# A change to a kernel

A Trainium2 kernel in raw Bass. Each change is traced through the code before it is run; then its result is given, and at the end why.

## The inputs

From the reference program:

~~~python
kernel_name = 'mk_seq_postln_d2_jaxref_r8_6c1e16'
~~~

The reference program's inputs, by name, type and shape:

~~~text
L0_attn_x: float32 [4, 512, 512]
L0_attn_A_log: float32 [512, 16]
L0_attn_D: float32 [512]
L0_attn_x_proj_w: float32 [48, 512]
L0_attn_dt_proj_w: float32 [512, 16]
L0_attn_dt_proj_b: float32 [512]
L0_ffn_router_w: float32 [512, 16]
L0_ffn_router_b: float32 [16]
L0_ffn_router_bias: float32 [16]
L0_ffn_ew1: float32 [16, 512, 128]
L0_ffn_eb1: float32 [16, 128]
L0_ffn_ew2: float32 [16, 512, 128]
L0_ffn_eb2: float32 [16, 128]
L0_ffn_ew3: float32 [16, 128, 512]
L0_ffn_eb3: float32 [16, 512]
L0_ffn_sw1: float32 [512, 256]
L0_ffn_sb1: float32 [256]
L0_ffn_sw2: float32 [512, 256]
L0_ffn_sb2: float32 [256]
L0_ffn_sw3: float32 [256, 512]
L0_ffn_sb3: float32 [512]
L1_attn_w_q: float32 [512, 512]
L1_attn_w_k: float32 [512, 512]
L1_attn_w_v: float32 [512, 512]
L1_attn_w_o: float32 [512, 512]
L1_ffn_w1: float32 [1792, 512]
L1_ffn_w1_scale: float32 [14, 4]
L1_ffn_w3: float32 [1792, 512]
L1_ffn_w3_scale: float32 [14, 4]
L1_ffn_w2: float32 [512, 1792]
L1_ffn_w2_scale: float32 [4, 14]
~~~

## The kernel

This version passes the check below. Parts that the changes do not touch are left out, as marked.

~~~python
from contextlib import ExitStack
import numpy as np
import concourse.bass as bass
from concourse import mybir
F32 = mybir.dt.float32
F32R = mybir.dt.float32r
ALU = mybir.AluOpType
ACT = mybir.ActivationFunctionType
AX = mybir.AxisListType
P = 128
BATCH, SEQ, DIM = 4, 512, 512
TOK = BATCH * SEQ
KC = DIM // P
TILES = TOK // P
NB = 512
BLOCKS = TOK // NB
PER_BLOCK = NB // P
STATE, RANK = 16, 16
EXPERTS, GROUPS, INTER = 16, 4, 128
MLPS = EXPERTS + 2
TOP = 2
SORTED = TOP * TILES + EXPERTS - 1
WUP = 2 * KC * INTER
WN = WUP + DIM
HEADS, DK = 32, 16
GHEADS = P // DK
UNITS = BATCH * KC
VPAD = 32
# ... lines 29 to 31 left out
EPS = 1e-5
FP8_MAX = 448.0
# ... lines 34 to 36 left out
        self.eng, self.sem, self.base, self.n = eng, sem, 0, 0
# ... lines 38 to 52 left out
        def _(pool):
            first = numbers[0]
            for n, after in zip(numbers, numbers[1:] + [None]):
                if after != n + 1:
                    pool.sem_clear(range(first, n + 1))
                    first = after
def scoped(nc, ctx, tag, reused=False, side=None):
    sems = []
    if reused:
        ctx.callback(clear, nc, sems)
    def sb(name, shape, dt=F32):
        return ctx.enter_context(nc.sbuf_tensor(f"{tag}_{name}", shape, dt, side=side))
    def ps(name, shape):
        return ctx.enter_context(nc.psum_tensor(f"{tag}_{name}", shape, F32))
    def sem(name):
        sems.append(ctx.enter_context(nc.semaphore(f"{tag}_{name}")))
        return sems[-1]
    return sb, ps, sem
# ... lines 71 to 75 left out
        sb, _, sem = scoped(nc, ctx, tag)
# ... lines 77 to 87 left out
def three(pe, out, lh, ll, rh, rl, first, last):
    pe.matmul(out, lh, rh, start=first, stop=False)
    pe.matmul(out, lh, rl, start=False, stop=False)
    return pe.matmul(out, ll, rh, start=False, stop=last)
def ssm(nc, a, g):
    with ExitStack() as ctx:
        sb, ps, sem = scoped(nc, ctx, "ssm", reused=True)
# ... lines 95 to 98 left out
        RING = 4
        STEPS = BATCH * STATE
# ... lines 101 to 139 left out
        dbx0_ready, dbx_ready, h_ready, hc_ready, hp_ready = sem("dbx0_ready"), sem("dbx_ready"), sem("h_ready"), sem("hc_ready"), sem("hp_ready")
        y_own, y_pool, y_read = sem("y_own"), sem("y_pool"), sem("y_read")
        da_ready, c_ready, skip_ready = sem("da_ready"), sem("c_ready"), sem("skip_ready")
        block = ctx.enter_context(nc.Block())
# ... lines 144 to 569 left out
PAIR = 2 * EXPERTS
def normalise_and_score(nc, a, g):
    with ExitStack() as ctx:
        sb, ps, sem = scoped(nc, ctx, "ln1", reused=True)
        RING, LAG = 4, 2
        stats = sb("stats", [P, TILES, 6])
        mv = sb("mv", [P, TILES, 2])
        std = sb("std", [P, TILES])
        rstd = sb("rstd", [P, TILES])
        eps = sb("eps", [P, 1])
# ... lines 580 to 585 left out
        pt = [ps(f"pt{k}", [P, KC, P]) for k in range(2)]
        plT = ps("plT", [P, NB])
        turned, x_ready, x_turned, hi_ready, lo_ready = (sem("turned"), sem("x_ready"), sem("x_turned"), sem("hi_ready"),
                                                         sem("lo_ready"))
        stats_ready, var_ready, std_ready, rstd_ready, eps_ready = (sem("stats_ready"), sem("var_ready"), sem("std_ready"),
                                                                    sem("rstd_ready"), sem("eps_ready"))
# ... lines 592 to 595 left out
        block = ctx.enter_context(nc.Block())
        @block.sync
        def _(sp):
            sp.dma_start(router[:], a["router_w"].rearrange("(c p) e -> p c e", p=P)).then_inc(router_in, 16)
            for dst, name in ((g.router_b, "router_b"), (g.router_bias, "router_bias"), (g.order, "order")):
                sp.dma_start(dst[:], a[name].partition_broadcast(P)).then_inc(g.router_in, 16)
            for s in range(2):
                sp.dma_start(g.raw[s][:], a["w123"][EXPERTS + s]).then_inc(g.shared_in[s], 16)
            sp.wait_ge(b3_zero, 1)
            for k in range(3):
                sp.dma_start(b3[k * PAIR:k * PAIR + MLPS, :], a["b3"]).then_inc(b3_in, 16)
            sp.wait_ge(select_set, 3)
            sp.dma_start(g.select_dram, select[:]).then_inc(g.selected, 16)
            sp.wait_ge(g.selected, 16)
# ... lines 610 to 636 left out
        def _(pe):
# ... lines 638 to 643 left out
            def turn(m):
                pe.wait_ge(x_ready, m + 1)
                if m >= 2:
                    pe.wait_ge(lo_ready, m - 1)
                for c in range(KC):
                    mm = pe.transpose(pt[m % 2][:, c, :], g.X[:, m, c * P:(c + 1) * P], g.ident[:])
                mm.then_inc(x_turned, 1)
            def products(out, first, last, chunks):
                cols = slice(first * P, last * P)
# ... lines 653 to 691 left out
        def _(dve):
# ... lines 693 to 696 left out
            def variance(t):
                dve.wait_ge(stats_ready, t + 1)
                nc.vector.bn_aggr(mv[:, t, :], stats[:, t, :]).then_inc(var_ready, 1)
# ... lines 700 to 702 left out
            def centre(m):
                dve.wait_ge(rstd_ready, m + 1)
                nc.vector.tensor_scalar(g.X[:, m, :], pr[m % RING][:], mv[:, m, 0:1], rstd[:, m:m + 1], ALU.subtract,
                                        ALU.mult).then_inc(x_ready, 1)
            def low_part(m):
                dve.wait_ge(hi_ready, m + 1)
                cols = slice(m * P, (m + 1) * P)
# ... lines 710 to 746 left out
RAWS, XS, EARLY_X = 8, 5, 3
# ... lines 748 to 758 left out
def route_and_share(nc, a, g):
    with ExitStack() as ctx:
        sb, ps, sem = scoped(nc, ctx, "route", reused=True)
# ... lines 762 to 780 left out
        steps, before, tile_no = spare([P, TILES]), spare([P, EXPERTS, EXPERTS]), spare([P, SORTED])
# ... lines 782 to 790 left out
        hh = sb("hh", [P, 2, NB], F32R)
        hl = sb("hl", [P, 2, NB], F32R)
        pg = [ps(f"pg{k}", [P, NB]) for k in range(2)]
        pu = [ps(f"pu{k}", [P, NB]) for k in range(2)]
        py = [ps(f"py{k}", [P, DIM]) for k in range(PER_BLOCK - 1)] + [g.pl]
# ... lines 796 to 800 left out
        turned, gate_hi, gate_ready, dve_chain = sem("turned"), sem("gate_hi"), sem("gate_ready"), sem("dve_chain")
        scattered = g.scattered
        g_ready, u_ready, s_ready, hh_ready = sem("g_ready"), sem("u_ready"), sem("s_ready"), sem("hh_ready")
        h_ready, hl_ready, y_ready, y_added = sem("h_ready"), sem("hl_ready"), sem("y_ready"), sem("y_added")
        owned = sem("owned")
        STEPS = 2 * BLOCKS
        block = ctx.enter_context(nc.Block())
        @block.sync
        def _(sp):
            sp.dma_start(inner[:], a["inner"].partition_broadcast(P)).then_inc(loaded, 16)
            sp.dma_start(steps[:], a["steps"].partition_broadcast(P)).then_inc(loaded, 16)
            sp.dma_start(before[:], a["before"].partition_broadcast(P)).then_inc(loaded, 16)
            sp.dma_start(tile_no[:], a["tile_no"].partition_broadcast(P)).then_inc(loaded, 16)
            sp.wait_ge(scattered, 16 * TOP * TILES)
            for j in range(EARLY_X):
                load_sorted(sp, g, g.early_x[j], j)
            sp.wait_ge(owned, 1)
            sp.wait_ge(y_added, PER_BLOCK * BLOCKS)
            for j in EARLY_W:
                load_expert(nc, sp, a, g, j)
        @block.gpsimd
        def _(pool):
            nc.gpsimd.memset(ones[:], 1.0).then_inc(consts, 1)
            pool.wait_ge(consts, 1)
            nc.gpsimd.affine_select(out=upper[:], in_=ones[:], compare_op=ALU.is_gt, fill=0.0, base=0,
                                    pattern=[[1, P]], channel_multiplier=-1).then_inc(consts, 1)
# ... lines 827 to 832 stand in the diff
        @block.tensor
        def _(pe):
            def up(q):
                e, tb = q // BLOCKS, q % BLOCKS
                cols = slice(tb * NB, (tb + 1) * NB)
                if q >= 2:
                    pe.wait_ge(h_ready, q - 1)
                for out, at, ready in ((pg, 0, g_ready), (pu, KC * INTER, u_ready)):
                    for c in range(KC):
                        w = slice(at + c * INTER, at + (c + 1) * INTER)
                        mm = three(pe, out[q % 2][:], g.wh[e][:, w], g.wl[e][:, w], g.XH[:, c, cols],
                                   g.XL[:, c, cols], c == 0, c == KC - 1)
                    mm.then_inc(ready, 1)
            def down(q):
                e = q // BLOCKS
                pe.wait_ge(hl_ready, q + 1)
                for j in range(PER_BLOCK):
                    cols = slice(j * P, (j + 1) * P)
# ... lines 851 to 859 left out
            def turn_gates(b):
# ... lines 861 to 863 left out
                mm.then_inc(turned, 1)
# ... lines 865 to 889 left out
        def _(act):
            def weigh(q):
                act.wait_ge(g_ready, q + 1)
                if q >= 2:
                    act.wait_ge(h_ready, q - 1)
                nc.scalar.activation(silu[:, q % 2, :], pg[q % 2][:], ACT.Silu,
                                     bias=g.raw[q // BLOCKS][:, WN:WN + 1]).then_inc(s_ready, 1)
# ... lines 897 to 921 left out
        def _(dve):
# ... lines 923 to 934 left out
            def gate_low(n, b):
                cols = slice(b * NB, (b + 1) * NB)
# ... lines 937 to 941 left out
            def do(ins):
                own.step(ins)
                own.settle()
# ... lines 945 to 1031 left out
def sorted_experts(nc, a, g):
    with ExitStack() as ctx:
        sb, ps, sem = scoped(nc, ctx, "exp", reused=True)
# ... lines 1035 to 1044 left out
        pt = [ps(f"pt{k}", [P, KC, P]) for k in range(2)]
        pgu = [ps(f"pgu{k}", [P, NB]) for k in range(2)]
        pr = [ps(f"pr{k}", [P, NB]) for k in range(2)]
        py = [ps(f"py{k}", [P, DIM]) for k in range(2)]
        x_in, w_in = g.x_in, g.w_in
        y_stored = [sem(f"y_stored{k}") for k in range(YS)]
        x_turned, xh_ready, xl_ready = sem("x_turned"), sem("xh_ready"), sem("xl_ready")
        up_hi, up_lo = sem("up_hi"), sem("up_lo")
        gu_ready, gu_copied, gu_turned = sem("gu_ready"), sem("gu_copied"), sem("gu_turned")
        s_ready, h_ready = sem("s_ready"), sem("h_ready")
        y_ready, y_copied = sem("y_ready"), sem("y_copied")
        block = ctx.enter_context(nc.Block())
# ... lines 1057 to 1089 left out
        def _(pool):
            def up_weights_hi(j):
                arrived(pool, w_in, j)
                if j >= 2:
                    pool.wait_ge(gu_ready, j - 1)
                nc.gpsimd.tensor_scalar(g.wh[j % 2][:, 0:WUP], raw[j % RAWS][:, 0:WUP], 1.0, 0.0, ALU.mult,
                                        ALU.add).then_inc(up_hi, 1)
            steps([(0, up_weights_hi)])
        @block.tensor
        def _(pe):
            def turn(j):
                arrived(pe, x_in, j)
                if j >= 2:
                    pe.wait_ge(xl_ready, j - 1)
                for c in range(KC):
                    mm = pe.transpose(pt[j % 2][:, c, :], x[j % XS][:, c * P:(c + 1) * P], g.ident[:])
                mm.then_inc(x_turned, 1)
            def up(j):
                k = j % 2
                pe.wait_ge(xl_ready, j + 1)
                pe.wait_ge(up_lo, j + 1)
                if j >= 2:
                    pe.wait_ge(gu_copied, j - 1)
                both = [w[k][:, 0:WUP].rearrange("p (n c i) -> p c n i", n=2, c=KC) for w in (g.wh, g.wl)]
                out = pgu[k][:, 0:GU].rearrange("p (n i) -> p n i", n=2)
                for c in range(KC):
                    mm = three(pe, out, xh[k][:, c, :], xl[k][:, c, :], both[0][:, c], both[1][:, c], c == 0, c == KC - 1)
                mm.then_inc(gu_ready, 1)
# ... lines 1118 to 1133 left out
            def x_hi(j):
                act.wait_ge(x_turned, j + 1)
                if j >= 2:
                    act.wait_ge(gu_ready, j - 1)
                nc.scalar.activation(xh[j % 2][:], pt[j % 2][:], ACT.Copy).then_inc(xh_ready, 1)
# ... lines 1139 to 1156 left out
        def _(dve):
            def x_lo(j):
                dve.wait_ge(xh_ready, j + 1)
                nc.vector.tensor_tensor(xl[j % 2][:], pt[j % 2][:], xh[j % 2][:].bitcast(F32),
                                        ALU.subtract).then_inc(xl_ready, 1)
            def hidden(j):
                dve.wait_ge(s_ready, j + 1)
                if j >= 2:
                    dve.wait_ge(y_ready, j - 1)
                nc.vector.scalar_tensor_tensor(out=h[j % 2][:], in0=pr[j % 2][:, INTER:GU], scalar=raw[j % RAWS][:, WN + 1:WN + 2],
                                               in1=silu[j % 2][:], op0=ALU.add, op1=ALU.mult).then_inc(h_ready, 1)
            def up_weights_lo(j):
                dve.wait_ge(up_hi, j + 1)
                nc.vector.tensor_tensor(g.wl[j % 2][:, 0:WUP], raw[j % RAWS][:, 0:WUP], g.wh[j % 2][:, 0:WUP].bitcast(F32),
                                        ALU.subtract).then_inc(up_lo, 1)
            steps([(0, x_lo), (2, hidden), (0, up_weights_lo)])
SET = 4
PAIRS = SET // 2
# ... lines 1175 to 1195 left out
        for pair in range(PAIRS):
# ... lines 1197 to 1200 left out
    STEPS = 2 * QTILES
    def __init__(self, nc, ctx):
        sb, _, sem = scoped(nc, ctx, "early", side="right")
# ... lines 1204 to 1216 left out
        sb, ps, sem = scoped(nc, ctx, "proj")
# ... lines 1218 to 1221 left out
        stats = sb("stats", [P, TILES, 6])
        mv = sb("mv", [P, TILES, 2])
        std = sb("std", [P, TILES])
        rstd = sb("rstd", [P, TILES])
        eps = sb("eps", [P, 1])
# ... lines 1227 to 1230 left out
        wh = [sb(f"wh{k}", [P, KC, DIM], F32R) for k in range(3)]
        wl = [[t[:, k % PAIRS, :] for t in (f.qs[2], f.ks[2]) for k in range(PAIRS)]]
# ... lines 1233 to 1237 left out
        pt = [ps(f"pt{k}", [P, KC, P]) for k in range(2)]
        po = [ps(f"po{k}", [P, NB]) for k in range(4)]
# ... lines 1240 to 1243 left out
        w_hi, v_lo, w_lo, pads, product = sem("w_hi"), sem("v_lo"), sem("w_lo"), sem("pads"), sem("product")
        added, stats_ready, var_ready, std_ready = sem("added"), sem("stats_ready"), sem("var_ready"), sem("std_ready")
        eps_ready, rstd_ready, x_ready, x_turned = sem("eps_ready"), sem("rstd_ready"), sem("x_ready"), sem("x_turned")
        xh_ready, xl_ready = sem("xh_ready"), sem("xl_ready")
# ... lines 1248 to 1304 left out
        block = ctx.enter_context(nc.Block())
# ... lines 1306 to 1433 left out
            def root(t):
                if t < TILES:
                    act.wait_ge(var_ready, t + 1)
                    nc.scalar.activation(std[:, t:t + 1], mv[:, t, 1:2], ACT.Sqrt, bias=eps[:, 0:1]).then_inc(std_ready, 1)
            def x_hi(m):
                if 0 <= m < TILES:
                    act.wait_ge(x_turned, m + 1)
                    nc.scalar.activation(g.XH[:, :, m * P:(m + 1) * P], pt[m % 2][:], ACT.Copy).then_inc(xh_ready, 1)
# ... lines 1442 to 1501 left out
            def centre(m):
                dve.wait_ge(rstd_ready, m + 1)
                if KC <= m < 3 * KC:
                    dve.wait_ge(w_lo, KC * (m // KC))
                elif m >= 3 * KC:
                    dve.wait_ge(v_lo, KC)
                nc.vector.tensor_scalar(g.X[:, m, :], g.Y[:, m, :], mv[:, m, 0:1], rstd[:, m:m + 1], ALU.subtract,
                                        ALU.mult).then_inc(x_ready, 1)
# ... lines 1510 to 1517 left out
            def variance(t):
                dve.wait_ge(stats_ready, t + 1)
                nc.vector.bn_aggr(mv[:, t, :], stats[:, t, :]).then_inc(var_ready, 1)
# ... lines 1521 to 1565 left out
def attend(nc, a, g):
    with ExitStack() as ctx:
        sb, ps, sem = scoped(nc, ctx, "att")
        f = g.first
        SETS = BATCH * HEADS // SET
        RING = 5
        STEPS = QTILES
# ... lines 1573 to 1595 left out
        o_copied, o_turned, o_done = sem("o_copied"), sem("o_turned"), sem("o_done")
        block = ctx.enter_context(nc.Block())
# ... lines 1598 to 1621 left out
        def load_v(sp, w):
            b, cols = w // (HEADS // SET), w % (HEADS // SET) * SET * VPAD
# ... lines 1624 to 1669 left out
        def _(pool):
            g.pair_weights.split_wo(pool)
            g.pair_weights.first_split(pool)
        @block.tensor
        def _(pe):
# ... lines 1675 to 1684 left out
            def first(step, item):
                w, qt, pair, k = step // STEPS, step % STEPS, item // 2, item % 2
# ... lines 1687 to 1760 left out
        def _(act):
            def exps(step, pair):
# ... lines 1763 to 1766 left out
                nc.scalar.activation(prob[step % 2][:, js, :], p_second[second_place(step, pair) % 2][:], ACT.Exp,
                                     scale=DK ** -0.5).then_inc(exp_done, 1)
# ... lines 1769 to 1773 left out
            def copy_out(s):
                act.wait_ge(pv_done, STEPS * (s + 1))
                if s >= 2:
                    act.wait_ge(o_turned, s - 1)
                else:
                    act.wait_ge(f.stored[s], 32 * UNITS)
                nc.scalar.activation(o_sb[s % 2][:], p_out[:], ACT.Copy).then_inc(o_copied, 1)
# ... lines 1781 to 1791 left out
        def _(dve):
# ... lines 1793 to 1805 left out
            def minus_low(w):
                dve.wait_ge(minus_hi, turned_by(w))
                nc.vector.scalar_tensor_tensor(out=minus[w % 2][:, :, 1, :], in0=top[w % 2][:], scalar=-1.0,
                                               in1=minus[w % 2][:, :, 0, :].bitcast(F32), op0=ALU.mult,
                                               op1=ALU.subtract).then_inc(minus_lo, 1)
            def divide(s):
                dve.wait_ge(o_turned, s + 1)
# ... lines 1813 to 1818 left out
                nc.vector.reciprocal(rec[:].unsqueeze(3), o[:, :, :, DK:DK + 1]).then_inc(divided, 1)
# ... lines 1820 to 1822 left out
                dst = g.Y[:, tile:tile + PER_BLOCK, at:at + SET * DK].rearrange("p t (h d) -> p t h d", d=DK)
                nc.vector.tensor_tensor(dst, o[:, :, :, 0:DK], rec[:].unsqueeze(3).to_broadcast([P, STEPS, SET, DK]),
                                        ALU.mult).then_inc(o_done, 1)
            for step in range(TOTAL):
# ... lines 1827 to 1829 left out
                        maximum(step + LEAD, item)
                    if kt == 0 and item == 0 and EARLY_SETS <= s + 1 < SETS:
                        minus_high(s + 1)
                    if kt == 0 and item == 1 and EARLY_SETS <= s + 1 < SETS:
                        minus_low(s + 1)
# ... lines 1835 to 1958 stand in the diff
    WN = W13 + 2 * DIM
    PIECE = 512
    PIECES = WN // PIECE
    WO = KC * DIM
    def __init__(self, nc, ctx, a):
        sb, _, sem = scoped(nc, ctx, "pairs")
# ... lines 1965 to 1967 left out
        self.wh = [sb(f"wh{s}", [P, self.WN], F32R) for s in range(2)]
        self.wl = [sb(f"wl{s}", [P, self.WN], F32R) for s in range(2)]
        self.wo_raw, self.wo_hi, self.wo_lo = (w[:, 0:self.WO] for w in (self.raw, self.wh[1], self.wl[1]))
        self.wo_in, self.wo_hi_ready, self.wo_lo_ready = sem("wo_in"), sem("wo_hi_ready"), sem("wo_lo_ready")
        self.w_in, self.sc_in = sem("w_in"), sem("sc_in")
        self.scaled, self.hi_ready, self.split_ready = sem("scaled"), sem("hi_ready"), sem("split_ready")
# ... lines 1974 to 1976 left out
    def split_wo(self, pool):
        pool.wait_ge(self.wo_in, 16)
        for c in range(KC):
            at = slice(c * DIM, (c + 1) * DIM)
            pool.tensor_scalar(self.wo_hi[:, at], self.wo_raw[:, at], 1.0, 0.0, ALU.mult, ALU.add).then_inc(self.wo_hi_ready, 1)
        for c in range(KC):
            at = slice(c * DIM, (c + 1) * DIM)
            pool.wait_ge(self.wo_hi_ready, c + 1)
            pool.tensor_tensor(self.wo_lo[:, at], self.wo_raw[:, at], self.wo_hi[:, at].bitcast(F32),
                               ALU.subtract).then_inc(self.wo_lo_ready, 1)
# ... lines 1987 to 1990 left out
    def first_split(self, pool):
        pool.wait_ge(self.sc_in, 16)
        self.scale(pool, 0)
# ... lines 1994 to 1996 left out
    def scale(self, pool, p):
        pool.wait_ge(self.w_in, 16 * p + 16)
        per = self.PIECE // P
        for k in range(self.PIECES):
# ... lines 2001 to 2003 left out
    def split(self, pool, p):
        s = p % 2
        for k in range(self.PIECES):
            at = slice(k * self.PIECE, (k + 1) * self.PIECE)
            pool.wait_ge(self.scaled, self.PIECES * p + k + 1)
            pool.tensor_scalar(self.wh[s][:, at], self.raw[:, at], 1.0, 0.0, ALU.mult, ALU.add).then_inc(self.hi_ready, 1)
        for k in range(self.PIECES):
            at = slice(k * self.PIECE, (k + 1) * self.PIECE)
# ... lines 2012 to 2022 stand in the diff
        silu = sb("silu", [P, 2, PAIR])
        h = sb("h", [P, PAIR])
        hq = sb("hq", [P, 2, PAIR])
        amax = sb("amax", [P, 2])
        scale = sb("scale", [P, 2])
        inv = sb("inv", [P, 2])
        hh = sb("hh", [P, 2, 2, P], F32R)
        hl = sb("hl", [P, 2, 2, P], F32R)
        stats = sb("stats", [P, TILES, 6])
        mv = sb("mv", [P, TILES, 2])
        std = sb("std", [P, TILES])
# ... lines 2034 to 2042 stand in the diff
        y_ready, y_added = sem("y_ready"), sem("y_added")
# ... lines 2044 to 2050 stand in the diff
                sp.wait_ge(f.split_ready, f.PIECES * p)
                f.load(sp, p)
            rows = out.rearrange("(t p) d -> p t d", p=P)
            for t in (*range(EARLY + 3), TILES - 3, TILES - 2, *range(EARLY + 3, TILES - 3), TILES - 1):
                if EARLY <= t < TILES - 3:
                    sp.wait_ge(late_ready, t - EARLY + 1)
                else:
                    sp.wait_ge(x_ready, t + 1 if t < EARLY else t + 1 - (TILES - 3 - EARLY))
                sp.dma_start(rows[:, t:t + 1, :], g.X[:, t:t + 1, :]).then_inc(stored, 16)
            sp.wait_ge(stored, 16 * TILES)
        @block.gpsimd
# ... lines 2062 to 2085 stand in the diff
                    pe.wait_ge(hl_ready, n - 1)
                for i in range(2):
                    mm = pe.transpose(pt[n % 2][:, i, :], hq[:, n % 2, i * P:(i + 1) * P], g.ident[:])
                mm.then_inc(turned, 1)
            def down(n):
                s = (n // TILES) % 2
                pe.wait_ge(hl_ready, n + 1)
                if n >= 2:
                    pe.wait_ge(y_added, n - 1)
                for i in range(2):
                    w = slice(W13 + i * DIM, W13 + (i + 1) * DIM)
# ... lines 2097 to 2106 stand in the diff
        @block.scalar
        def _(act):
            def roots(lo, hi):
                act.wait_ge(var_ready, hi)
                nc.scalar.activation(std[:, lo:hi], mv[:, lo:hi, 1], ACT.Sqrt, bias=eps[:, 0:1]).then_inc(std_ready, 1)
            act.wait_ge(eps_ready, 1)
            for n in range(STEPS + 1):
                if n < STEPS:
                    act.wait_ge(g_ready, n + 1)
                    if n >= 2:
                        act.wait_ge(h_ready, n - 1)
                    nc.scalar.activation(silu[:, n % 2, :], pg[n % 2][:, 0:PAIR], ACT.Silu).then_inc(s_ready, 1)
                if n:
                    m = n - 1
# ... lines 2121 to 2127 stand in the diff
                    roots(EARLY, TILES - 3)
            def centre_late(t):
                act.wait_ge(moved_ready, 1)
                nc.scalar.activation(g.X[:, t, :], g.Y[:, t, :], ACT.Identity, bias=moved[:, t:t + 1],
                                     scale=rstd[:, t:t + 1]).then_inc(late_ready, 1)
            roots(TILES - 3, TILES - 1)
            for t in range(EARLY, EARLY + 3):
                centre_late(t)
            roots(TILES - 1, TILES)
            for t in range(EARLY + 3, TILES - 3):
# ... lines 2138 to 2144 stand in the diff
                    dve.wait_ge(hq_ready, n)
                nc.vector.tensor_tensor(h[:], pg[n % 2][:, PAIR:2 * PAIR], silu[:, n % 2, :], ALU.mult).then_inc(h_ready, 1)
                dve.wait_ge(h_ready, n + 1)
                nc.vector.tensor_reduce(amax[:], h[:].rearrange("p (i k) -> p i k", k=P), AX.X, ALU.max,
                                        apply_absolute_value=True).then_inc(amax_ready, 1)
                dve.wait_ge(amax_ready, n + 1)
                nc.vector.tensor_scalar(scale[:], amax[:], 1.0 / FP8_MAX, 1e-12, ALU.mult, ALU.add).then_inc(scale_ready, 1)
                dve.wait_ge(scale_ready, n + 1)
                nc.vector.reciprocal(inv[:], scale[:]).then_inc(inv_ready, 1)
                dve.wait_ge(inv_ready, n + 1)
                if n >= 2:
                    dve.wait_ge(turned, n - 1)
                nc.vector.tensor_scalar(hq[:, n % 2, 0:P], h[:, 0:P], inv[:, 0:1], scale[:, 0:1], ALU.mult, ALU.mult)
                nc.vector.tensor_scalar(hq[:, n % 2, P:PAIR], h[:, P:PAIR], inv[:, 1:2], scale[:, 1:2], ALU.mult,
# ... lines 2159 to 2165 stand in the diff
                if n >= TILES:
                    dve.wait_ge(y_added, n - TILES + 1)
                base = g.X if n < TILES else g.Y
                nc.vector.tensor_tensor(g.Y[:, t, :], py[n % 2][:], base[:, t, :], ALU.add).then_inc(y_added, 1)
            def stats_of(t):
                dve.wait_ge(y_added, LAST + t + 1)
                nc.vector.bn_stats(stats[:, t, :], g.Y[:, t, :]).then_inc(stats_ready, 1)
                dve.wait_ge(stats_ready, t + 1)
                nc.vector.bn_aggr(mv[:, t, :], stats[:, t, :]).then_inc(var_ready, 1)
            def inverse_std(k, lo, hi):
                dve.wait_ge(std_ready, k + 1)
                nc.vector.reciprocal(rstd[:, lo:hi], std[:, lo:hi]).then_inc(rstd_ready, 1)
            def shift(lo, hi):
                dve.wait_ge(rstd_ready, 2)
                nc.vector.scalar_tensor_tensor(out=moved[:, lo:hi], in0=mv[:, lo:hi, 0], scalar=-1.0, in1=rstd[:, lo:hi],
                                               op0=ALU.mult, op1=ALU.mult).then_inc(moved_ready, 1)
            def centre(k, t):
                dve.wait_ge(rstd_ready, k + 1)
                nc.vector.tensor_scalar(g.X[:, t, :], g.Y[:, t, :], mv[:, t, 0:1], rstd[:, t:t + 1], ALU.subtract,
                                        ALU.mult).then_inc(x_ready, 1)
# ... lines 2186 to 2213 left out
def program(nc, a, out):
# ... lines 2215 to 2223 left out
    with ExitStack() as ctx:
        sb, _, sem = scoped(nc, ctx, "all")
        g.scattered, g.gathered = sem("scattered"), [sem(f"gathered{k}") for k in range(4)]
        g.v_landed, g.selected = sem("v_landed"), sem("selected")
        g.ident = sb("ident", [P, P])
# ... lines 2229 to 2234 left out
        g.Y = sums[:].rearrange("p (t d) -> p t d", t=TILES)
        g.X = sb("X", [P, TILES, DIM])
        ssm(nc, a, g)
        with ExitStack() as later:
            sb, _, _ = scoped(nc, later, "later")
            g.XH = sb("XH", [P, KC, TOK], F32R)
            g.XL = sb("XL", [P, KC, TOK], F32R)
            with ExitStack() as moe:
                sb, _, sem = scoped(nc, moe, "mlps", reused=True)
# ... lines 2244 to 2246 left out
                g.router_b, g.b3 = sb("router_b", [P, EXPERTS]), sb("b3", [3 * PAIR, DIM], F32R)
# ... lines 2248 to 2251 left out
                g.early_x = [sb(f"early_x{k}", [P, DIM]) for k in range(EARLY_X)]
                g.x_in, g.w_in = [sem(f"x_in{k}") for k in range(XS)], [sem(f"w_in{k}") for k in range(RAWS)]
                with ExitStack() as scores:
                    _, ps, _ = scoped(nc, scores, "scores")
                    g.pl = ps("pl", [P, DIM])
# ... lines 2257 to 2259 left out
            early = ctx.enter_context(ExitStack())
            g.first = FirstSets(nc, early)
            normalise_and_project(nc, a, g)
        with ExitStack() as last:
            sb, _, _ = scoped(nc, last, "last")
            g.pair_weights = PairWeights(nc, last, a)
            attend(nc, a, g)
# ... lines 2267 to 2274 stand in the diff
        return np.ascontiguousarray(v)
    def columns(v):
        return dense(v.reshape(-1, P).T)
    def halves(w):
        return w.reshape(DIM, 2, INTER).transpose(1, 0, 2)
# ... lines 2280 to 2285 left out
    w3 = np.concatenate([x["L0_ffn_ew3"], x["L0_ffn_sw3"].reshape(2, INTER, DIM)])
    b1 = np.concatenate([x["L0_ffn_eb1"], x["L0_ffn_sb1"].reshape(2, INTER)])
    b2 = np.concatenate([x["L0_ffn_eb2"], x["L0_ffn_sb2"].reshape(2, INTER)])
    b3 = np.concatenate([x["L0_ffn_eb3"], x["L0_ffn_sb3"].reshape(1, DIM), np.zeros((1, DIM), np.float32)])
    w13 = np.stack([by_pair(x["L1_ffn_w1"]), by_pair(x["L1_ffn_w3"])], 3)
    w13 = w13.transpose(2, 1, 0, 3, 4).reshape(FPAIRS, P, KC * 4 * P)
    down = x["L1_ffn_w2"].T.reshape(FPAIRS, 2, P, DIM).transpose(0, 2, 1, 3).reshape(FPAIRS, P, 2 * DIM)
# ... lines 2293 to 2329 left out
~~~

## The check

Each version is built for the chip and then run in the instruction-level simulator with its race detector on. The run must end, and the outputs must be finite and agree with the reference within bounds. A version can fail by a data race, a semaphore race, a deadlock, NaN or inf, wrong values, a read of memory that it has not written, or a refusal by the build. The simulator fills memory that was never written with NaN and refuses most reads of bytes that still belong to an earlier tile. The race detector takes semaphore waits and drains, with what follows from them, as order. Queue order serves between TensorE's matmuls and transposes, except in the row-tile case below; on another engine it does not order a compute instruction's write after an earlier compute instruction's read, whatever the distance. It also counts as data races, when nothing orders them, two engines on one PSUM bank and 32-partition quadrant, reads included; two matmuls from different row tiles of one tiling mode into one bank and quadrant; and two Pool instructions in which different Q7 cores both read or both write the same 16 partitions, the cores being counted from each operand's start partition. A wait on an engine's compute instruction covers its earlier compute instructions. Most reads of SBUF or PSUM bytes last written under another tensor's name are refused, padding included.

## Change 1, to the kernel above

~~~diff
--- before.py
+++ after.py
@@ -827,6 +827,8 @@
             pool.wait_ge(placed, 1)
             for t in range(TILES):
                 for k in range(TOP):
+                    if TOP * t + k >= 3:
+                        pool.wait_ge(scattered, 16 * (TOP * t + k - 2))
                     nc.gpsimd.indirect_dma_start(g.sorted_x, bass.IndirectOffsetOnAxis(g.at[:, k, t:t + 1], 0),
                                                  g.X[:, t, :], None).then_inc(scattered, 16)
             pool.wait_ge(scattered, 16 * TOP * TILES)
@@ -1835,124 +1837,6 @@
                 if kt == 2 and s:
                     divide(s - 1)
             divide(SETS - 1)
-def out_and_normalise(nc, a, g):
-    with ExitStack() as ctx:
-        sb, ps, sem = scoped(nc, ctx, "out")
-        f = g.pair_weights
-        wh, wl = f.wo_hi, f.wo_lo
-        th, tl = (w[:, f.WO:f.WO + 2 * DIM].rearrange("p (s c k) -> p s c k", s=2, k=P) for w in (f.wh[1], f.wl[1]))
-        stats = sb("stats", [P, TILES, 6])
-        mv = sb("mv", [P, TILES, 2])
-        std = sb("std", [P, TILES])
-        rstd = sb("rstd", [P, TILES])
-        eps = sb("eps", [P, 1])
-        amax, scale, inv, factor = (sb(n, [P, TILES, KC]) for n in ("amax", "scale", "inv", "factor"))
-        xq = sb("xq", [P, 2, DIM])
-        RING = 4
-        pt = [ps(f"pt{k}", [P, KC, P]) for k in range(2)]
-        po = [ps(f"po{k}", [P, DIM]) for k in range(RING)]
-        px = [ps(f"px{k}", [P, KC, P]) for k in range(2)]
-        turned, th_ready, tl_ready, product = sem("turned"), sem("th_ready"), sem("tl_ready"), sem("product")
-        eps_ready, stats_ready, var_ready, std_ready = sem("eps_ready"), sem("stats_ready"), sem("var_ready"), sem("std_ready")
-        rstd_ready, x_ready, amax_ready, scale_ready = sem("rstd_ready"), sem("x_ready"), sem("amax_ready"), sem("scale_ready")
-        inv_ready, xq_ready, x_turned = sem("inv_ready"), sem("xq_ready"), sem("x_turned")
-        xh_ready, xl_ready, factor_ready = sem("xh_ready"), sem("xl_ready"), sem("factor_ready")
-        block = ctx.enter_context(nc.Block())
-        def each(n, *stages):
-            for lag, do in stages:
-                if 0 <= n - lag < TILES:
-                    do(n - lag)
-        @block.tensor
-        def _(pe):
-            def turn(t):
-                if t >= 2:
-                    pe.wait_ge(tl_ready, t - 1)
-                for c in range(KC):
-                    mm = pe.transpose(pt[t % 2][:, c, :], g.Y[:, t, c * P:(c + 1) * P], g.ident[:])
-                mm.then_inc(turned, 1)
-            def outputs(t):
-                pe.wait_ge(tl_ready, t + 1)
-                if t >= RING:
-                    pe.wait_ge(x_ready, t - RING + 1)
-                pe.matmul(po[t % RING][:], g.ident[:], g.X[:, t, :], start=True, stop=False)
-                for c in range(KC):
-                    w = slice(c * DIM, (c + 1) * DIM)
-                    mm = three(pe, po[t % RING][:], th[:, t % 2, c, :], tl[:, t % 2, c, :], wh[:, w], wl[:, w],
-                               False, c == KC - 1)
-                mm.then_inc(product, 1)
-            def turn_x(t):
-                pe.wait_ge(xq_ready, t + 1)
-                if t >= 2:
-                    pe.wait_ge(xl_ready, t - 1)
-                for c in range(KC):
-                    mm = pe.transpose(px[t % 2][:, c, :], xq[:, t % 2, c * P:(c + 1) * P], g.ident[:])
-                mm.then_inc(x_turned, 1)
-            turn(0)
-            for n in range(TILES + 4):
-                each(n, (-1, turn), (0, outputs), (2, turn_x))
-        @block.scalar
-        def _(act):
-            def turned_hi(t):
-                act.wait_ge(turned, t + 1)
-                if t >= 2:
-                    act.wait_ge(product, t - 1)
-                nc.scalar.activation(th[:, t % 2], pt[t % 2][:], ACT.Copy).then_inc(th_ready, 1)
-            def root(t):
-                act.wait_ge(var_ready, t + 1)
-                nc.scalar.activation(std[:, t:t + 1], mv[:, t, 1:2], ACT.Sqrt, bias=eps[:, 0:1]).then_inc(std_ready, 1)
-            def x_hi(t):
-                act.wait_ge(x_turned, t + 1)
-                nc.scalar.activation(g.XH[:, :, t * P:(t + 1) * P], px[t % 2][:], ACT.Copy).then_inc(xh_ready, 1)
-            def quantised(t):
-                act.wait_ge(factor_ready, t + 1)
-                if t >= 2:
-                    act.wait_ge(x_turned, t - 1)
-                for c in range(KC):
-                    cols = slice(c * P, (c + 1) * P)
-                    ins = nc.scalar.activation(xq[:, t % 2, cols], g.X[:, t, cols], ACT.Copy, scale=factor[:, t, c:c + 1])
-                ins.then_inc(xq_ready, 1)
-            act.wait_ge(eps_ready, 1)
-            turned_hi(0)
-            for n in range(TILES + 4):
-                each(n, (1, root), (-1, turned_hi), (3, x_hi), (1, quantised))
-        @block.vector
-        def _(dve):
-            nc.vector.memset(eps[:], EPS).then_inc(eps_ready, 1)
-            def turned_lo(t):
-                dve.wait_ge(th_ready, t + 1)
-                nc.vector.tensor_tensor(tl[:, t % 2], pt[t % 2][:], th[:, t % 2].bitcast(F32),
-                                        ALU.subtract).then_inc(tl_ready, 1)
-            def variance(t):
-                dve.wait_ge(product, t + 1)
-                nc.vector.bn_stats(stats[:, t, :], po[t % RING][:]).then_inc(stats_ready, 1)
-                dve.wait_ge(stats_ready, t + 1)
-                nc.vector.bn_aggr(mv[:, t, :], stats[:, t, :]).then_inc(var_ready, 1)
-            def centre(t):
-                dve.wait_ge(std_ready, t + 1)
-                nc.vector.reciprocal(rstd[:, t:t + 1], std[:, t:t + 1]).then_inc(rstd_ready, 1)
-                dve.wait_ge(rstd_ready, t + 1)
-                nc.vector.tensor_scalar(g.X[:, t, :], po[t % RING][:], mv[:, t, 0:1], rstd[:, t:t + 1], ALU.subtract,
-                                        ALU.mult).then_inc(x_ready, 1)
-            def largest(t):
-                dve.wait_ge(x_ready, t + 1)
-                nc.vector.tensor_reduce(amax[:, t, :], g.X[:, t, :].rearrange("p (c k) -> p c k", k=P), AX.X,
-                                        ALU.max, apply_absolute_value=True).then_inc(amax_ready, 1)
-            def block_scale(t):
-                dve.wait_ge(amax_ready, t + 1)
-                nc.vector.tensor_scalar(scale[:, t, :], amax[:, t, :], 1.0 / FP8_MAX, 1e-12, ALU.mult,
-                                        ALU.add).then_inc(scale_ready, 1)
-                dve.wait_ge(scale_ready, t + 1)
-                nc.vector.reciprocal(inv[:, t, :], scale[:, t, :]).then_inc(inv_ready, 1)
-                dve.wait_ge(inv_ready, t + 1)
-                nc.vector.tensor_tensor(factor[:, t, :], inv[:, t, :], scale[:, t, :], ALU.mult).then_inc(factor_ready, 1)
-            def x_lo(t):
-                dve.wait_ge(xh_ready, t + 1)
-                cols = slice(t * P, (t + 1) * P)
-                nc.vector.tensor_tensor(g.XL[:, :, cols], px[t % 2][:], g.XH[:, :, cols].bitcast(F32),
-                                        ALU.subtract).then_inc(xl_ready, 1)
-            turned_lo(0)
-            for n in range(TILES + 4):
-                each(n, (4, x_lo), (1, centre), (1, largest), (-1, turned_lo), (1, block_scale), (0, variance))
 class PairWeights:
     PAIR = 2 * P
     W13 = KC * 2 * PAIR
@@ -2012,11 +1896,12 @@
             pool.wait_ge(self.hi_ready, self.PIECES * p + k + 1)
             pool.tensor_tensor(self.wl[s][:, at], self.raw[:, at], self.wh[s][:, at].bitcast(F32),
                                ALU.subtract).then_inc(self.split_ready, 1)
-def quantised_mlp(nc, a, g, out):
+def output_and_mlp(nc, a, g, out):
     with ExitStack() as ctx:
         sb, ps, sem = scoped(nc, ctx, "ffn")
         f = g.pair_weights
         PAIR, W13, wh, wl = f.PAIR, f.W13, f.wh, f.wl
+        wo_hi, wo_lo = f.wo_hi, f.wo_lo
         STEPS = FPAIRS * TILES
         LAST = STEPS - TILES
         EARLY = 8
@@ -2034,9 +1919,9 @@
         rstd = sb("rstd", [P, TILES])
         eps = sb("eps", [P, 1])
         moved = sb("moved", [P, TILES])
-        pg = [ps(f"pg{k}", [P, 2 * PAIR]) for k in range(2)]
-        pt = [ps(f"pt{k}", [P, 2, P]) for k in range(2)]
-        py = [ps(f"py{k}", [P, DIM]) for k in range(2)]
+        banks = [ps(f"bank{k}", [P, NB]) for k in range(8)]
+        pg, py = banks[0:2], banks[4:6]
+        pt = [b[:, 0:2 * P].rearrange("p (i k) -> p i k", k=P) for b in banks[2:4]]
         g_ready, s_ready, h_ready = sem("g_ready"), sem("s_ready"), sem("h_ready")
         amax_ready, scale_ready, inv_ready = sem("amax_ready"), sem("scale_ready"), sem("inv_ready")
         hq_ready, turned, hh_ready, hl_ready = sem("hq_ready"), sem("turned"), sem("hh_ready"), sem("hl_ready")
@@ -2044,7 +1929,137 @@
         eps_ready, stats_ready, var_ready = sem("eps_ready"), sem("stats_ready"), sem("var_ready")
         std_ready, rstd_ready, x_ready, stored = sem("std_ready"), sem("rstd_ready"), sem("x_ready"), sem("stored")
         moved_ready, late_ready = sem("moved_ready"), sem("late_ready")
+        th, tl = (w[:, f.WO:f.WO + 2 * DIM].rearrange("p (s c k) -> p s c k", s=2, k=P) for w in (f.wh[1], f.wl[1]))
+        o_stats = sb("o_stats", [P, TILES, 6])
+        o_mv = sb("o_mv", [P, TILES, 2])
+        o_std = sb("o_std", [P, TILES])
+        o_rstd = sb("o_rstd", [P, TILES])
+        o_eps = sb("o_eps", [P, 1])
+        o_amax, o_scale, o_inv, factor = (sb(f"o_{n}", [P, TILES, KC]) for n in ("o_amax", "o_scale", "o_inv", "factor"))
+        xq = sb("o_xq", [P, 2, DIM])
+        RING = 4
+        turn_banks, po, px_banks = banks[0:2], banks[2:2 + RING], banks[2 + RING:]
+        pto, px = ([b[:].rearrange("p (c k) -> p c k", k=P) for b in pair] for pair in (turn_banks, px_banks))
+        o_turned, th_ready, tl_ready, product = sem("o_turned"), sem("o_th_ready"), sem("o_tl_ready"), sem("o_product")
+        o_eps_ready, o_stats_ready, o_var_ready, o_std_ready = sem("o_eps_ready"), sem("o_stats_ready"), sem("o_var_ready"), sem("o_std_ready")
+        o_rstd_ready, o_x_ready, o_amax_ready, o_scale_ready = sem("o_rstd_ready"), sem("o_x_ready"), sem("o_amax_ready"), sem("o_scale_ready")
+        o_inv_ready, xq_ready, x_turned = sem("o_inv_ready"), sem("o_xq_ready"), sem("o_x_turned")
+        xh_ready, xl_ready, factor_ready = sem("o_xh_ready"), sem("o_xl_ready"), sem("o_factor_ready")
         block = ctx.enter_context(nc.Block())
+        def up(pe, n):
+            p, t = n // TILES, n % TILES
+            s = p % 2
+            if p == 0:
+                pe.wait_ge(xl_ready, t + 1)
+            if t == 0:
+                pe.wait_ge(f.split_ready, f.PIECES * (p + 1))
+            if n >= 2:
+                pe.wait_ge(h_ready, n - 1)
+            for c in range(KC):
+                w = slice(c * 2 * PAIR, (c + 1) * 2 * PAIR)
+                cols = slice(t * P, (t + 1) * P)
+                mm = three(pe, pg[n % 2][:], g.XH[:, c, cols], g.XL[:, c, cols], wh[s][:, w], wl[s][:, w],
+                           c == 0, c == KC - 1)
+            mm.then_inc(g_ready, 1)
+        def each(n, *stages):
+            for lag, do in stages:
+                if 0 <= n - lag < TILES:
+                    do(n - lag)
+        @block.tensor
+        def _(pe):
+            def turn(t):
+                if t >= 2:
+                    pe.wait_ge(tl_ready, t - 1)
+                for c in range(KC):
+                    mm = pe.transpose(pto[t % 2][:, c, :], g.Y[:, t, c * P:(c + 1) * P], g.ident[:])
+                mm.then_inc(o_turned, 1)
+            def outputs(t):
+                pe.wait_ge(tl_ready, t + 1)
+                if t >= RING:
+                    pe.wait_ge(o_x_ready, t - RING + 1)
+                pe.matmul(po[t % RING][:], g.ident[:], g.X[:, t, :], start=True, stop=False)
+                for c in range(KC):
+                    w = slice(c * DIM, (c + 1) * DIM)
+                    mm = three(pe, po[t % RING][:], th[:, t % 2, c, :], tl[:, t % 2, c, :], wo_hi[:, w], wo_lo[:, w],
+                               False, c == KC - 1)
+                mm.then_inc(product, 1)
+            def turn_x(t):
+                pe.wait_ge(xq_ready, t + 1)
+                if t >= 2:
+                    pe.wait_ge(xl_ready, t - 1)
+                for c in range(KC):
+                    mm = pe.transpose(px[t % 2][:, c, :], xq[:, t % 2, c * P:(c + 1) * P], g.ident[:])
+                mm.then_inc(x_turned, 1)
+            turn(0)
+            for n in range(TILES + 1):
+                each(n, (-1, turn), (0, outputs), (2, turn_x))
+            up(pe, 0)
+            turn_x(TILES - 1)
+            up(pe, 1)
+        @block.scalar
+        def _(act):
+            def turned_hi(t):
+                act.wait_ge(o_turned, t + 1)
+                if t >= 2:
+                    act.wait_ge(product, t - 1)
+                nc.scalar.activation(th[:, t % 2], pto[t % 2], ACT.Copy).then_inc(th_ready, 1)
+            def root(t):
+                act.wait_ge(o_var_ready, t + 1)
+                nc.scalar.activation(o_std[:, t:t + 1], o_mv[:, t, 1:2], ACT.Sqrt, bias=o_eps[:, 0:1]).then_inc(o_std_ready, 1)
+            def x_hi(t):
+                act.wait_ge(x_turned, t + 1)
+                nc.scalar.activation(g.XH[:, :, t * P:(t + 1) * P], px[t % 2], ACT.Copy).then_inc(xh_ready, 1)
+            def quantised(t):
+                act.wait_ge(factor_ready, t + 1)
+                if t >= 2:
+                    act.wait_ge(x_turned, t - 1)
+                for c in range(KC):
+                    cols = slice(c * P, (c + 1) * P)
+                    ins = nc.scalar.activation(xq[:, t % 2, cols], g.X[:, t, cols], ACT.Copy, scale=factor[:, t, c:c + 1])
+                ins.then_inc(xq_ready, 1)
+            act.wait_ge(o_eps_ready, 1)
+            turned_hi(0)
+            for n in range(TILES + 4):
+                each(n, (1, root), (-1, turned_hi), (3, x_hi), (1, quantised))
+        @block.vector
+        def _(dve):
+            nc.vector.memset(o_eps[:], EPS).then_inc(o_eps_ready, 1)
+            nc.vector.memset(eps[:], EPS).then_inc(eps_ready, 1)
+            def turned_lo(t):
+                dve.wait_ge(th_ready, t + 1)
+                nc.vector.tensor_tensor(tl[:, t % 2], pto[t % 2], th[:, t % 2].bitcast(F32),
+                                        ALU.subtract).then_inc(tl_ready, 1)
+            def variance(t):
+                dve.wait_ge(product, t + 1)
+                nc.vector.bn_stats(o_stats[:, t, :], po[t % RING][:]).then_inc(o_stats_ready, 1)
+                dve.wait_ge(o_stats_ready, t + 1)
+                nc.vector.bn_aggr(o_mv[:, t, :], o_stats[:, t, :]).then_inc(o_var_ready, 1)
+            def centre(t):
+                dve.wait_ge(o_std_ready, t + 1)
+                nc.vector.reciprocal(o_rstd[:, t:t + 1], o_std[:, t:t + 1]).then_inc(o_rstd_ready, 1)
+                dve.wait_ge(o_rstd_ready, t + 1)
+                nc.vector.tensor_scalar(g.X[:, t, :], po[t % RING][:], o_mv[:, t, 0:1], o_rstd[:, t:t + 1], ALU.subtract,
+                                        ALU.mult).then_inc(o_x_ready, 1)
+            def largest(t):
+                dve.wait_ge(o_x_ready, t + 1)
+                nc.vector.tensor_reduce(o_amax[:, t, :], g.X[:, t, :].rearrange("p (c k) -> p c k", k=P), AX.X,
+                                        ALU.max, apply_absolute_value=True).then_inc(o_amax_ready, 1)
+            def block_scale(t):
+                dve.wait_ge(o_amax_ready, t + 1)
+                nc.vector.tensor_scalar(o_scale[:, t, :], o_amax[:, t, :], 1.0 / FP8_MAX, 1e-12, ALU.mult,
+                                        ALU.add).then_inc(o_scale_ready, 1)
+                dve.wait_ge(o_scale_ready, t + 1)
+                nc.vector.reciprocal(o_inv[:, t, :], o_scale[:, t, :]).then_inc(o_inv_ready, 1)
+                dve.wait_ge(o_inv_ready, t + 1)
+                nc.vector.tensor_tensor(factor[:, t, :], o_inv[:, t, :], o_scale[:, t, :], ALU.mult).then_inc(factor_ready, 1)
+            def x_lo(t):
+                dve.wait_ge(xh_ready, t + 1)
+                cols = slice(t * P, (t + 1) * P)
+                nc.vector.tensor_tensor(g.XL[:, :, cols], px[t % 2], g.XH[:, :, cols].bitcast(F32),
+                                        ALU.subtract).then_inc(xl_ready, 1)
+            turned_lo(0)
+            for n in range(TILES + 4):
+                each(n, (4, x_lo), (1, centre), (1, largest), (-1, turned_lo), (1, block_scale), (0, variance))
         @block.sync
         def _(sp):
             for p in range(1, FPAIRS):
@@ -2062,24 +2077,13 @@
         def _(pool):
             for p in range(1, FPAIRS):
                 f.scale(pool, p)
+                if p == 1:
+                    pool.wait_ge(product, TILES)
                 if p >= 2:
                     pool.wait_ge(y_ready, (p - 1) * TILES)
                 f.split(pool, p)
         @block.tensor
         def _(pe):
-            def up(n):
-                p, t = n // TILES, n % TILES
-                s = p % 2
-                if t == 0:
-                    pe.wait_ge(f.split_ready, f.PIECES * (p + 1))
-                if n >= 2:
-                    pe.wait_ge(h_ready, n - 1)
-                for c in range(KC):
-                    w = slice(c * 2 * PAIR, (c + 1) * 2 * PAIR)
-                    cols = slice(t * P, (t + 1) * P)
-                    mm = three(pe, pg[n % 2][:], g.XH[:, c, cols], g.XL[:, c, cols], wh[s][:, w], wl[s][:, w],
-                               c == 0, c == KC - 1)
-                mm.then_inc(g_ready, 1)
             def turn(n):
                 pe.wait_ge(hq_ready, n + 1)
                 if n >= 2:
@@ -2097,10 +2101,10 @@
                     mm = three(pe, py[n % 2][:], hh[:, n % 2, i, :], hl[:, n % 2, i, :], wh[s][:, w], wl[s][:, w],
                                i == 0, i == 1)
                 mm.then_inc(y_ready, 1)
-            for n in range(STEPS + 2):
-                if n < STEPS:
-                    up(n)
-                if 1 <= n <= STEPS:
+            for n in range(1, STEPS + 2):
+                if n + 1 < STEPS:
+                    up(pe, n + 1)
+                if n <= STEPS:
                     turn(n - 1)
                 if n >= 2:
                     down(n - 2)
@@ -2121,7 +2125,7 @@
                     act.wait_ge(turned, m + 1)
                     if m >= 2:
                         act.wait_ge(y_ready, m - 1)
-                    nc.scalar.activation(hh[:, m % 2], pt[m % 2][:], ACT.Copy).then_inc(hh_ready, 1)
+                    nc.scalar.activation(hh[:, m % 2], pt[m % 2], ACT.Copy).then_inc(hh_ready, 1)
                 if n == LAST + EARLY + 2:
                     roots(0, EARLY)
                 if n == STEPS - 1:
@@ -2138,7 +2142,6 @@
                 centre_late(t)
         @block.vector
         def _(dve):
-            nc.vector.memset(eps[:], EPS).then_inc(eps_ready, 1)
             def hidden(n):
                 dve.wait_ge(s_ready, n + 1)
                 if n:
@@ -2159,7 +2162,7 @@
                                         ALU.mult).then_inc(hq_ready, 1)
             def low(n):
                 dve.wait_ge(hh_ready, n + 1)
-                nc.vector.tensor_tensor(hl[:, n % 2], pt[n % 2][:], hh[:, n % 2].bitcast(F32), ALU.subtract).then_inc(hl_ready, 1)
+                nc.vector.tensor_tensor(hl[:, n % 2], pt[n % 2], hh[:, n % 2].bitcast(F32), ALU.subtract).then_inc(hl_ready, 1)
             def add(n):
                 t = n % TILES
                 dve.wait_ge(y_ready, n + 1)
@@ -2267,8 +2270,7 @@
             early.close()
             g.XH = sb("XH", [P, KC, TOK], F32R)
             g.XL = sb("XL", [P, KC, TOK], F32R)
-            out_and_normalise(nc, a, g)
-            quantised_mlp(nc, a, g, out)
+            output_and_mlp(nc, a, g, out)
 def laid_out(x):
     import numpy as np
     def dense(v):
~~~

### Trace

1. The hunks in order.
- `route_and_share`, Pool: before scatter number i = TOP·t+k, for i ≥ 3, `wait_ge(scattered, 16*(i-2))` is added.
- `out_and_normalise` is removed: its scope, Block, PSUM tensors `pt`, `po`, `px` and semaphores.
- `quantised_mlp` becomes `output_and_mlp`. It has eight PSUM tensors `bank0..7`: `pg` = 0,1; `pt` = 2,3 (first 256 columns); `py` = 4,5.
- The output stage moves into the same Block: `turn_banks` = 0,1, `po` = 2..5, `px` = 6,7, with `o_` tensors and semaphores.
- `up` takes `pe` and, for p = 0, waits on `xl_ready`. `up(0)`, `turn_x(15)` and `up(1)` end the first PE part.
- Pool waits `product` ≥ 16 before `split` of p = 1.
- The PE MLP loop starts at n = 1 with `up(n+1)`. The `eps` memset moves, `pt` loses `[:]`, and the two calls become one.

2. Space. SBUF in bytes per partition: Y, X, XH and XL take 4 × 32768 = 131072, and ident 512. The pair weights have WN = 3072, so 5 × 12288 = 61440. `silu`, `h`, `hq`, `hh` and `hl` take 2048+1024+2048+2048+2048 = 9216. The small ffn tensors are 384+128+64+64+4+64+24 = 732. The `o_` tensors are 384+128+64+64+4+1024+4096 = 5764. The sum is 208736. The Trainium skill puts usable space at 224 − 16 KiB, about 208 KiB, which leaves about 4,100. The scale table and a few tensors of the outer scope are left out, so the exact total is open; the printed lines show no overflow. PSUM is 8 × 2048 = 16 KiB, exactly full, and `g.pl` belongs to a scope that closed earlier.

3. Names and shapes. The generators unpack to two (`pto, px`) and four (`o_amax, o_scale, o_inv, factor`). `px_banks = banks[6:]` has two entries. `pto[t % 2]` is already a [P, 4, 128] pattern, the shape of `th[:, t % 2]`. `pt[n % 2]` is [P, 2, 128], matching `hh[:, n % 2]`. The MLP `turned`, `x_ready` and `stats_ready` keep names apart from `o_turned`, `o_x_ready` and `o_stats_ready`. No name is read before it is written.

4. Can PE reach a cycle? The first loop runs n = 0..16, so `turn_x` covers t = 0..14. `up(0)` needs `xl_ready` ≥ 1, which DVE posts at its n = 4 from `x_turned` 1. It also needs `split_ready` ≥ PIECES, fed by Pool's first split in the earlier block. `turn_x(15)` needs `xq_ready` 16 and `xl_ready` 14. `x_lo(13)` runs at DVE n = 17 and needs only `x_turned` 14, already issued. `up(1)` needs `xl_ready` 2. In the second part, at n = 1, `up(2)` needs `h_ready` 1, from g_ready 1, which is already issued. At the last trips, `up(STEPS-1)` comes at n = STEPS−2 and `down(STEPS-1)` at n = STEPS+1. No cycle appears.

5. Does `up(0)` overwrite bank 0 while the transposed tile is being read? Its last output-stage tile is t = 14 (bank 1: t = 15). `outputs(15)` waited `tl_ready` ≥ 16. `turned_lo(15)` follows ACT's copy through `th_ready` 16, so both readers of both banks are finished before `up(0)`.

6. Are banks 2..5 free for the MLP? `turn(0)` writes bank 2 after `hq_ready` 1. DVE issues that after its whole first part, and a wait on a later DVE instruction covers `centre(12)`, the last reader of that bank. `down(0)` into bank 4 waits `hl_ready` 1, which comes after `centre(14)`. Banks 6 and 7 have no second use.

7. XH and XL now have no block barrier between writer and reader. `up(t)` for p = 0 waits `xl_ready` ≥ t+1. `x_lo(t)` itself waits `xh_ready` ≥ t+1, so columns t·128..t·128+127 of both are written. For p = 1, earlier waits have reached 16.

8. Is `wh[1]` overwritten while `wo_hi` and `th` live in it? Pool's `split(1)` comes after `product` ≥ 16, when PE's last read of `wo_hi`, `wo_lo`, `th` and `tl` is complete. The DVE read of `th` for t = 15 precedes `tl_ready` 16, which PE waited on. `scale(1)` touches only `raw`; `load(1)` waits `split_ready` ≥ PIECES, after the reads for p = 0, and the `wo_raw` reads are Pool work of `attend`. Closed by the added `pool.wait_ge(product, TILES)`.

9. g.Y and g.X. `add(0)` writes g.Y tile 0 after `y_ready` 1, later on PE than every `o_turned` transpose. g.X is first rewritten by `centre` after all sixteen tiles of the last pair, far behind ACT's `quantised`, which `xq_ready` and `x_turned` order. `eps` is set once and `act.wait_ge(eps_ready, 1)` remains.

10. The scatter hunk. Scatters 0, 1 and 2 (t=0 k=0; t=0 k=1; t=1 k=0) are issued without any wait, each `.then_inc(scattered, 16)`. Before scatter 3, Pool waits `scattered` ≥ 16·(3−2) = 16. The issued total is then 48, with no earlier wait on that semaphore in this loop. Which increments can bring it to 16? Scatter 0's sixteen can, and so can scatter 1's or 2's, or a mixture, because each is posted by engines that finish independently.

11. Does the Pool queue order these completions? The Trainium skill, in its DMA page, says two DMAs through one engine are not ordered in their writes, nothing orders DMAs across the 16 engines, and two in flight on one semaphore let a wait pass on the later one's increments. So no order holds. Middle trip, i = 16: wait ≥ 224 with 256 issued, so up to two later DMAs can stand in. Last trip, i = 31: wait ≥ 464 with 496 issued. Every one of the 29 waits has two spare DMAs.

12. Is the ambiguity harmless because the waits protect no data? No buffer is reused, since `g.X` and `g.at` are only read and `sorted_x` rows are distinct. The data therefore stays right, yet the race detector judges the wait itself: a wait that different increments can meet is a semaphore race. The old waits, `16 * TOP * TILES` = 512 on Pool and SP, need every increment and have no such choice. Elsewhere slots in flight have separate semaphores (`x_in{k}`, `w_in{k}`, `y_stored{k}`), and `w_in` of the pair weights has one load outstanding. The new waits are the only partial ones found on a multi-DMA semaphore in the printed lines.

13. Weighing. The merged stage holds together in steps 3 to 9; SBUF in step 2 is tight but not shown over. The scatter waits come much earlier in the run and are ambiguous from the first one, value 16 with 48 outstanding. The forecast is a semaphore race on `scattered` in `route_and_share`.

Verdict before the run: it fails with a semaphore race (chance of passing: 10 in 100).

### Result

The version failed with a semaphore race.

~~~text
SemaphoreRace: Pool (I-5053) waits for semaphore $100 all_scattered >= 16, which can be met by Pool (I-5044) (incremented it to 16) and also by Pool (I-5050) (incremented it to 48): on hardware the wait may pass after either.
~~~

## Trying a fix

Step 10 found this fault: the message is its first added wait, `scattered` (`$100 all_scattered`) >= 16 before scatter 3, which I-5044 or I-5050 can meet with 48 issued. A repair must count every scatter issued before the wait, while keeping at most three in flight.

~~~diff
--- before.py
+++ after.py
@@ -828,6 +828,6 @@
             for t in range(TILES):
                 for k in range(TOP):
-                    if TOP * t + k >= 3:
-                        pool.wait_ge(scattered, 16 * (TOP * t + k - 2))
+                    if TOP * t + k >= 3 and (TOP * t + k) % 3 == 0:
+                        pool.wait_ge(scattered, 16 * (TOP * t + k))
                     nc.gpsimd.indirect_dma_start(g.sorted_x, bass.IndirectOffsetOnAxis(g.at[:, k, t:t + 1], 0),
                                                  g.X[:, t, :], None).then_inc(scattered, 16)
~~~

Pool now waits before scatters 3, 6, ... 30 for 48, 96, ... 480, each the full total issued so far. Every later increment is ordered after that wait, and the final 512 still counts all 32 scatters. No semaphore, buffer or byte is added, and every wait is reachable. What remains is the merged stage, which the early failure may have kept from being judged; its printed waits hold, but left-out lines could hide a second fault. Chance of passing: 87 in 100.

The patched version passed the check.

The run confirms that waiting for the full count issued removes the race and that the merged stage passes with it; no chip run of the patched version is shown. The fault is cured, and the limit of three in flight kept, with more order than that limit needs: each group of three drains before the next starts, so the sliding overlap is given up. Three semaphores used in turn could keep it; that was not tried. So the try's statement that a repair must count every scatter issued before the wait is too strict.

## Why change 1 failed

The rule, which the message bears out: an increment that a wait does not count, and that could otherwise stand in for one it counts, is safe only when it is ordered after the wait or after the increments counted. The spare scatters were neither.

In the printed lines, only the full count, 512 on Pool and SP, was awaited before the change. There the bad waits guard no reuse, so passing early would only loosen the pacing; no chip run of this version is shown.

The trace in hindsight. The forecast was right, and step 10 decided it. Step 11 recounts correctly (224 of 256, 464 of 496).

Step 9 passes over the output stage's own `centre`, which already rewrites `g.X` tile by tile, ordered through `product` after the reads by PE. For the MLP's `centre`, its "after all sixteen tiles of the last pair" is unsupported: the calls of `centre` are left out, and `roots(0, EARLY)` needs only `var_ready` 8, so early tiles may be rewritten sooner. Two more statements rest on left-out lines: step 8's "`scale(1)` touches only `raw`" and step 12's "`sorted_x` rows are distinct".

The patched version keeps the merged stage. That settles, for the check, the SBUF total left open in step 2, the bank reuse of steps 5 and 6, and the cycle question of step 4.

To carry over. When a change adds a wait on a semaphore that several instructions increment, find every increment that the wait does not count. If one could stand in for a counted increment and is ordered neither after the wait nor after the increments counted, different completions can meet the wait, even when it guards no data.
